# A change to a kernel

A Trainium2 kernel in raw Bass. Each change is traced through the code before it is run; then its result is given, and at the end why.

## The inputs

From the reference program:

~~~python
kernel_name = 'mk_vit_tower_cls_d4_tok_img768_r4_af86bf'
~~~

The reference program's inputs, by name, type and shape:

~~~text
x: float32 [64, 64, 64, 3]
cls_tok: float32 [1, 1, 192]
L0_tok_W: float32 [768, 192]
L0_tok_b: float32 [192]
L0_tok_pos_emb: float32 [16, 192]
L0_attn_qkv_w: float32 [576, 192]
L0_attn_qkv_b: float32 [576]
L0_attn_proj_w: float32 [192, 192]
L0_attn_proj_b: float32 [192]
L0_attn_q_norm_w: float32 [16]
L0_attn_k_norm_w: float32 [16]
L0_ffn_norm1_w: float32 [192]
L0_ffn_w_qkv: float32 [192, 1152]
L0_ffn_w_out: float32 [768, 192]
L0_ffn_norm2_w: float32 [192]
L0_ffn_w_router: float32 [192, 16]
L0_ffn_w_gate_up: float32 [16, 192, 768]
L0_ffn_w_down: float32 [16, 384, 192]
L1_attn_A_real: float32 [192, 64]
L1_attn_A_imag: float32 [192, 64]
L1_attn_B_mat: float32 [192, 64]
L1_attn_C_mat: float32 [192, 64]
L1_attn_log_delta: float32 [192]
L1_ffn_w1: float32 [768, 192]
L1_ffn_b1: float32 [768]
L1_ffn_alpha_w1: float32 [768]
L1_ffn_alpha_a1: float32 [192]
L1_ffn_w2: float32 [192, 768]
L1_ffn_b2: float32 [192]
L1_ffn_alpha_w2: float32 [192]
L1_ffn_alpha_a2: float32 [768]
L2_attn_qkv_w: float32 [576, 192]
L2_attn_qkv_b: float32 [576]
L2_attn_qkv_B: float32 [576, 192]
L2_attn_proj_w: float32 [192, 192]
L2_attn_proj_b: float32 [192]
L2_attn_proj_B: float32 [192, 192]
L2_ffn_moe0_W1: float32 [192, 768]
L2_ffn_moe0_b1: float32 [768]
L2_ffn_moe0_W2: float32 [768, 192]
L2_ffn_moe0_b2: float32 [192]
L2_ffn_A1_W: float32 [5, 192, 768]
L2_ffn_A1_b: float32 [5, 768]
L2_ffn_A2_W: float32 [5, 768, 192]
L2_ffn_A2_b: float32 [5, 192]
L2_ffn_G_W: float32 [6, 192, 2]
L2_ffn_mids: int32 [64]
L3_attn_sp_w: float32 [16, 192]
L3_attn_sp_b: float32 [16]
L3_attn_in_w: float32 [576, 192]
L3_attn_in_b: float32 [576]
L3_attn_out_w: float32 [192, 192]
L3_attn_out_b: float32 [192]
L3_attn_qw: float32 []
L3_ffn_Wg: float32 [192, 4]
L3_ffn_bg: float32 [4]
L3_ffn_W1: float32 [4, 192, 768]
L3_ffn_b1: float32 [4, 768]
L3_ffn_W2: float32 [4, 768, 192]
L3_ffn_b2: float32 [4, 192]
~~~

## The kernel

This version passes the check below. Parts that the changes do not touch are left out, as marked.

~~~python
from contextlib import ExitStack
import numpy as np
import concourse.bass as bass
from concourse import mybir
from concourse.alu_op_type import AluOpType as ALU
F32 = mybir.dt.float32
BF16 = mybir.dt.bfloat16
I32 = mybir.dt.int32
U32 = mybir.dt.uint32
ACT = mybir.ActivationFunctionType
AX_X = mybir.AxisListType.X
B = 64
# ... lines 13 to 20 left out
NC = 4
# ... lines 22 to 34 left out
EARLY = 6
# ... lines 36 to 46 left out
class Env:
# ... lines 48 to 59 left out
    def idle_products(self, n, bank, width=512):
        for _ in range(n):
            self.nc.tensor.matmul(self.ps[bank][:, 0:width], self.ident, self.con[:, 0:width], start=True, stop=True)
    def route_early(self, pe, router, src, bank, lo, hi):
        E = router.wr.shape[2]
        for t in range(lo, hi):
            for a in range(2):
                last = self.nc.tensor.matmul(self.ps[bank][:, 256 + t * E:256 + (t + 1) * E], src[:, a, t * 128:(t + 1) * 128], router.wr[:, a],
                                             start=a == 0, stop=a == 1)
        return last
# ... lines 70 to 78 left out
class Norm:
    def __init__(self, env, name, x, done, counts, var_banks=(1,) * NC, left=0):
        self.env, self.x, self.done, self.counts, self.var_banks = env, x, done, counts, list(var_banks)
# ... lines 82 to 90 left out
    def mean(self, pe, c):
        if c > 0:
            pe.wait_ge(self.centred, c)
        for v in range(c - 1, -1, -1):
            if self.var_banks[v] == self.mean_bank:
                pe.wait_ge(self.log_var, v + 1)
                break
        if c < self.kept:
            pe.wait_ge(self.done, self.counts[c])
        nc, env = self.env.nc, self.env
        for a in range(2):
            last = nc.tensor.matmul(env.ps[self.mean_bank][0:HD, 0:CW], env.mean_w, chunk(env.h, c)[:, a], start=a == 0, stop=a == 1)
        last.then_inc(self.mean_ready, 1)
    def centre(self, dve, c):
        nc, env = self.env.nc, self.env
# ... lines 106 to 109 left out
        nc, env = self.env.nc, self.env
# ... lines 111 to 115 left out
        nc, env = self.env.nc, self.env
# ... lines 117 to 125 left out
        nc, env = self.env.nc, self.env
# ... lines 127 to 133 left out
        nc, env = self.env.nc, self.env
# ... lines 135 to 137 left out
    def overlapped(self, first, second, engine, start, stop=NC, begun=False):
# ... lines 139 to 146 left out
        self.env, self.region, self.name, self.dram = env, region, name, dram
# ... lines 148 to 238 left out
        self.env, self.prm_dram, self.steps = env, dram["prm"], 0
# ... lines 240 to 348 left out
def stage_tokens(env, patches, w, pos, response, ahead=()):
    nc = env.nc
    with ExitStack() as ctx:
# ... lines 352 to 387 left out
        def _(pe):
            pe.wait_ge(w_in, 16)
            for c in range(NC):
# ... lines 391 to 399 left out
                else:
                    ln.mean(pe, c - 1)
# ... lines 402 to 404 left out
            env.idle_products(2, 0)
# ... lines 406 to 440 left out
def stage_narrow_attention(env, name, weights, rms=False, quantum=False, response=None, ahead=(), before=None, left=0, first_rms=None, router=None):
# ... lines 442 to 445 left out
    with ExitStack() as ctx:
# ... lines 447 to 494 left out
        if first_rms is not None:
            first_rms.bank, first_rms.ready_src = ps[3], ln.ready
        carried = range(before.kept, NC) if before is not None else ()
# ... lines 498 to 506 left out
        def _(pe):
# ... lines 508 to 545 left out
            def scores(g):
# ... lines 547 to 558 left out
                if quantum and g == 0:
                    env.idle_products(2, 7)
# ... lines 561 to 664 left out
                pe.wait_ge(wo_in, 32)
                states()
            project_k(0)
            for c in carried:
                before.mean(pe, c)
            if quantum:
                env.idle_products(1, 4)
                state_norms()
            project_q(0)
            for c in carried:
                before.var(pe, c)
            if rms:
                head_mean_square(0)
                head_mean_square(1)
            for m in range(2):
                project_v(0, m)
            if rms:
                head_mean_square(2)
                head_mean_square(3)
            env.idle_products(5 if rms else 2 if before is None else 1, 4)
            scores(0)
            if rms:
                env.idle_products(1, 1)
            for c in range(NC):
                more = c + 1 < NC
                turn_values(2 * c)
                if c >= 1:
                    ln.mean(pe, c - 1)
                scores(2 * c + 1)
                turn_values(2 * c + 1)
                if c >= 1:
                    ln.var(pe, c - 1)
                turn_weights(2 * c)
                if more:
                    project_k(c + 1)
                if not more and first_rms is not None:
                    first_rms.mean(pe, 0)
                elif not more:
                    env.idle_products(1, 2)
                weigh(2 * c)
                if rms and more:
                    head_mean_square(NT * (c + 1))
                turn_weights(2 * c + 1)
                if rms and more:
                    head_mean_square(NT * (c + 1) + 1)
                if more:
                    project_q(c + 1)
                elif first_rms is not None:
                    first_rms.mean(pe, 1)
                else:
                    env.idle_products(1, 2)
                weigh(2 * c + 1)
                if not more:
                    env.idle_products(1, 2)
                if rms and more:
                    head_mean_square(NT * (c + 1) + 2)
                turn_context(2 * c)
                if rms and more:
                    head_mean_square(NT * (c + 1) + 3)
                if more:
                    project_v(c + 1, 0)
                if quantum:
                    turn_fidelities(c)
                turn_context(2 * c + 1)
                if more:
                    project_v(c + 1, 1)
                    scores(2 * c + 2)
                else:
                    env.idle_products(1, 2)
                project_out(c)
            if not left:
                env.idle_products(1, 2)
                ln.mean(pe, L)
                if router is None:
                    env.idle_products(1, 2)
                else:
                    pe.wait_ge(router.small_in, 48)
                    pe.wait_ge(ln.ready, L)
                    env.route_early(pe, router, x, 3, 0, EARLY // 2)
                    env.idle_products(1, 2, 256)
# ... lines 745 to 751 stand in the diff
            def take(c, t):
                is_k, m = t < 2, t % 2
                n = NT * c + t
                act.wait_ge(k_proj if is_k else q_proj, 2 * c + m + 1)
                if c >= 2:
                    if is_k:
                        act.wait_ge(k_spread, 2 * (c - 1))
                    else:
                        act.wait_ge(scored, GPC * (c - 1))
                dst = (k if is_k else q)[:, c % 2, m, 0:CW]
                bias = cols(env, pre + ("_kb" if is_k else "_qb"))[0:HD, m:m + 1]
                nc.scalar.activation(dst, ps[2 + m][0:HD, 0:CW], ACT.Identity, bias=bias).then_inc(qk_evicted, 1)
                if rms:
                    act.wait_ge(qk_evicted, n + 1)
                    if n >= 2:
                        act.wait_ge(head_ms, n - 1)
                    nc.scalar.activation(rsq[:, n % 2], dst, ACT.Square).then_inc(head_sq, 1)
            def take_states():
                for m in range(2):
                    act.wait_ge(s_proj, m + 1)
                    nc.scalar.activation(st[:, m, 0:CW], ps[6 + m][:, 0:CW], ACT.Identity,
                                         bias=cols(env, name + ("_spb", "_spbx")[m])).then_inc(s_taken, 1)
                act.wait_ge(s_taken, 1)
                nc.scalar.activation(ssq[:], st[:, 0, 0:CW], ACT.Square).then_inc(s_squared, 1)
            def take_norms(n):
                if n == 0:
                    act.wait_ge(s_norm, 1)
                else:
                    act.wait_ge(s_factor, n)
                fn, arg = ((ACT.Ln, {"bias": tiny[:, 0:1]}), (ACT.Exp, {"scale": 0.5}),
                           (ACT.Ln, {"bias": tiny[:, 1:2]}), (ACT.Exp, {"scale": -1.0}))[n]
                nc.scalar.activation(srs[:], ps[5][:, 0:CW] if n == 0 else srs[:], fn, **arg).then_inc(s_factor, 1)
            def square_overlaps(g):
                act.wait_ge(scored, g + 1)
                if g >= 2:
                    act.wait_ge(fid_ready, g - 1)
                nc.scalar.activation(osq[:, g % 2].rearrange("p f e k -> p (f e k)"), ps[4][:, 2 * HN * N:2 * HN * N + 4 * N],
                                     ACT.Square, scale=HW ** 0.25).then_inc(ov_squared, 1)
            def head_rms(t):
                act.wait_ge(head_ms, t + 1)
                if t >= 2:
                    act.wait_ge(head_scaled, t - 1)
                nc.scalar.activation(rrs[:, t % 2], ps[0][0:HD, 0:CW], ACT.Ln, bias=env.rms_eps[0:HD, :]).then_inc(head_log, 1)
                act.wait_ge(head_log, t + 1)
                nc.scalar.activation(rrs[:, t % 2], rrs[:, t % 2], ACT.Exp, scale=-0.5).then_inc(head_rstd, 1)
            def take_values(g):
                for f in range(GI // 2):
                    n = g * FV + f
                    act.wait_ge(vt_ready, n + 1)
                    if g >= 2 and f == 0:
                        act.wait_ge(ctx_ready, g - 1)
                    nc.scalar.activation(vt[:, g % 2, 2 * f:2 * f + 2].rearrange("p i a f -> p (i a f)"),
                                         ps[5 + n % 2][0:HH * N, 0:4 * HD], ACT.Copy).then_inc(vt_evicted, 1)
                if quantum:
                    n = g * FV + FV - 1
                    act.wait_ge(vt_ready, n + 1)
                    if g >= 2:
                        act.wait_ge(o_proj, 2 * (g // GPC))
                    nc.scalar.activation(xt[:, g % 2].rearrange("p f a d -> p (f a d)"), ps[5 + n % 2][0:4 * N, 0:4 * HD],
                                         ACT.Copy).then_inc(vt_evicted, 1)
            def exponent(g):
                act.wait_ge(shifted, g + 1)
                nc.scalar.activation(p[:, g % 2], p[:, g % 2], ACT.Exp, scale=HW ** -0.5).then_inc(expd, 1)
            def take_weights(g):
                act.wait_ge(pt_ready, g + 1)
                if g >= 2:
                    act.wait_ge(ctx_ready, g - 1)
                nc.scalar.activation(pt[:, g % 2].rearrange("p a b -> p (a b)"), ps[7][0:HH * N, 0:512], ACT.Copy).then_inc(pt_evicted, 1)
            def take_fidelities(c):
                act.wait_ge(qt_ready, c + 1)
                if c >= 1:
                    act.wait_ge(o_proj, 2 * c)
                nc.scalar.activation(qt[:, :, :, 0:QR], ps[0][0:4 * N, :].rearrange("p (g f q) -> p g f q", g=GPC, f=2)[:, :, :, 0:QR],
                                     ACT.Copy).then_inc(qt_moved, 1)
            def take_context(g):
                c = g // GPC
                act.wait_ge(ct_turned, g + 1)
                if c >= 2:
                    act.wait_ge(o_proj, 2 * (c - 1))
                for a in range(2):
# ... lines 832 to 867 left out
            for c in range(NC):
# ... lines 869 to 881 left out
                if not more and first_rms is not None:
# ... lines 883 to 890 left out
                if not more and first_rms is not None:
                    first_rms.factor(act, 0)
                take_weights(2 * c + 1)
                if not more and first_rms is not None:
# ... lines 895 to 912 left out
        def _(pool):
# ... lines 914 to 918 left out
            if response is not None:
# ... lines 920 to 929 left out
        def _(dve):
# ... lines 931 to 1026 left out
            for c in range(NC):
                more = c + 1 < NC
                if response is not None and c == NC - 1:
# ... lines 1030 to 1045 left out
                if not more and first_rms is not None:
                    first_rms.scale(dve, 0)
                scale_context(2 * c + 1)
                if not more and first_rms is not None:
# ... lines 1050 to 1065 left out
class Rms:
    def __init__(self, env, name, src, dst, w, bank, ready_src=None, per_chunk=1, early=False):
        self.bank = env.ps[bank]
        new_sem = env.handed_sem if early else env.sem
        self.env, self.src, self.dst, self.w, self.ready_src, self.per_chunk = env, src, dst, w, ready_src, per_chunk
# ... lines 1071 to 1075 left out
    def square(self, act, c):
        nc, env = self.env.nc, self.env
        if self.ready_src is not None:
# ... lines 1079 to 1082 left out
    def mean(self, pe, c):
        nc, env = self.env.nc, self.env
        pe.wait_ge(self.squared, c + 1)
        if c > 0:
            pe.wait_ge(self.log_mean, c)
        for a in range(2):
            last = nc.tensor.matmul(self.bank[0:HD, 0:CW], env.mean_w, self.sq[:, c % 2, a], start=a == 0, stop=a == 1)
        last.then_inc(self.mean_ready, 1)
    def factor(self, act, c):
        nc, env = self.env.nc, self.env
# ... lines 1093 to 1104 left out
def stage_wide_attention(env, name, weights, n1, before, router, ahead=()):
    nc = env.nc
    x, x2, ps = env.x, env.x2, env.ps
# ... lines 1108 to 1114 left out
    with ExitStack() as ctx:
# ... lines 1116 to 1135 left out
        n1.bank, n1.ready_src = ps[0], before.ready
        before.mean_bank = before.var_banks[L] = 1
        n2 = Rms(env, name + "_n2", x, x2, cols(env, "n2w"), 1, added, 2)
        n2.sq, n2.rs = rsq2, rrs2
# ... lines 1140 to 1155 left out
        def _(pe):
            def project(c, t):
# ... lines 1158 to 1171 left out
                for a in range(2):
                    last = nc.tensor.matmul(ps[2 + t % 2][0:rows, 0:CW], w[:, a, at:at + rows],
                                            chunk(x2, c)[:, a], start=a == 0, stop=a == 1)
# ... lines 1175 to 1177 left out
                pe.wait_ge(turned, TQK * (c + 1))
                if g >= 1:
                    pe.wait_ge(masked, g)
                for i in range(GI):
                    i16 = (g % GPC) * GI + i
                    for e in range(2):
                        last = nc.tensor.matmul(ps[4 + e][0:R, i * KC:(i + 1) * KC], q[e * WD:(e + 1) * WD, c % 2, i16, :],
                                                k[e * WD:(e + 1) * WD, c % 2, :, i16 * N:(i16 + 1) * N], start=True, stop=True)
                last.then_inc(scored, 1)
            def bank(g, j):
                n = fill_of(g, j)
                if n >= 2:
                    pe.wait_ge(moved, n - 1)
                return ps[6 + n % 2]
            def turn_values(g):
                c = g // GPC
                pe.wait_ge(taken, NT * (c + 1))
                to = bank(g, 0)
                for i in range(GI):
                    last = nc.tensor.transpose(to[0:KS, i * WD:(i + 1) * WD],
                                               vs[:, c % 2, (g % GPC) * GI + i].rearrange("p g k -> p (g k)"), env.ident[0:WD, 0:WD])
                last.then_inc(filled, 1)
            def weigh(g, u):
                if u == 0:
                    pe.wait_ge(normed, g + 1)
                if u < 4:
                    to, e = bank(g, 1 + u), u % 2
                    for i in range(4):
                        last = nc.tensor.transpose(to[0:KS, i * R:(i + 1) * R],
                                                   p[:, g % 2, e, 4 * (u // 2) + i].rearrange("p g k -> p (g k)"), env.ident[0:R, 0:R])
                else:
                    j = u - 4
                    pe.wait_ge(moved, fill_of(g, 2 + 2 * j) + 1)
                    to = bank(g, 1 + u)
                    for i in range(4):
                        for e in range(2):
                            last = nc.tensor.matmul(to[e * WD:(e + 1) * WD, i * R:(i + 1) * R], vt[:, g % 2, 4 * j + i, :],
                                                    pt[:, g % 2, e, 4 * j + i, :], start=True, stop=True)
                last.then_inc(filled, 1)
            def project_out(c, parts):
                pe.wait_ge(moved, fill_of(GPC * c + GPC - 1, 6) + 1)
                for m in parts:
                    if c + 1 < NC:
                        pe.wait_ge(taken, NT * (c + 2))
                    else:
                        pe.wait_ge(added, 2 * (c - 1) + m + 1)
                    for j in range(JQ):
                        last = nc.tensor.matmul(ps[2 + m][0:HD, 0:CW], wo[:, j, m * HD:(m + 1) * HD], cx[:, c % 2, j],
                                                start=j == 0, stop=j == JQ - 1)
                    last.then_inc(out_ready, 1)
            pe.wait_ge(w_in, 64)
            for t in range(NT):
                project(0, t)
                if t == 1:
                    before.mean(pe, L)
                if t == 4:
                    before.var(pe, L)
                if t >= 1:
                    env.idle_products(1, 6, 256)
            scores(0)
            turn_values(0)
            for c in range(NC):
                more = c + 1 < NC
                if more:
                    project(c + 1, 0)
                else:
                    env.idle_products(1, 0)
                scores(2 * c + 1)
                turn_values(2 * c + 1)
                if c >= 1:
                    n2.mean(pe, c - 1)
                if not more:
                    env.idle_products(3, 0)
                if more:
                    project(c + 1, 1)
                if c + 2 < NC:
                    n1.mean(pe, c + 2)
                for u in range(6):
                    weigh(2 * c, u)
                    if more:
# ... lines 1258 to 1265 stand in the diff
                        project(c + 1, 8 + u)
                project_out(c, (0,))
                if more:
# ... lines 1269 to 1277 stand in the diff
                n = NT * c + t
                act.wait_ge(projected, n + 1)
                if t < TQK:
                    r = TQK * c + t
                    if r >= RB:
                        act.wait_ge(turned, r - RB + 1)
                    nc.scalar.activation(raw[:, r % RB], ps[2 + t % 2][:, 0:CW], ACT.Copy).then_inc(taken, 1)
                else:
                    if c >= 2 and t == TQK:
                        act.wait_ge(filled, fill_of(GPC * (c - 2) + GPC - 1, 0) + 1)
                    for v in range(2 if t == TQK else 1):
                        last = nc.scalar.activation(vs[:, c % 2, :, 2 * (t - TQK) + v, 0:N],
                                                    ps[2 + t % 2][v * WD:(v + 1) * WD, 0:CW].rearrange("p (i k) -> p i k", k=N), ACT.Copy)
                    last.then_inc(taken, 1)
            def take_values(g):
                n = fill_of(g, 0)
                act.wait_ge(filled, n + 1)
                if g >= 2:
                    act.wait_ge(filled, fill_of(g - 2, 6) + 1)
                nc.scalar.activation(vt[:, g % 2].rearrange("p i d -> p (i d)"), ps[6 + n % 2][0:KS, 0:GI * WD], ACT.Copy).then_inc(moved, 1)
            def exponent(g):
                act.wait_ge(shifted, g + 1)
                nc.scalar.activation(s[:], s[:], ACT.Exp, scale=WD ** -0.5).then_inc(expd, 1)
            def move_weighed(g, u):
                c, n = g // GPC, fill_of(g, 1 + u)
                act.wait_ge(filled, n + 1)
                if u < 4:
                    nc.scalar.activation(pt[:, g % 2, u % 2, 4 * (u // 2):4 * (u // 2) + 4].rearrange("p i r -> p (i r)"),
                                         ps[6 + n % 2][0:KS, 0:4 * R], ACT.Copy).then_inc(moved, 1)
                else:
                    if c >= 2:
                        act.wait_ge(out_ready, 2 * (c - 1))
                    o = ((g % GPC) * GI + 4 * (u - 4)) * N
                    nc.scalar.activation(cx[:, c % 2, :, o:o + 4 * N].rearrange("p j (i n) -> p i j n", n=N),
                                         ps[6 + n % 2][:, 0:4 * R].rearrange("p (i j n) -> p i j n", i=4, j=JQ), ACT.Copy).then_inc(moved, 1)
            act.preload_act_table_set("natural_log_exp_and_others")
            for t in range(NT):
                if t == TQK:
                    act.wait_ge(zeroed, 1)
                take(0, t)
                if t == 3:
                    before.square(act, L)
                if t == 5:
                    before.rstd(act, L)
            for c in range(NC):
                more = c + 1 < NC
                take_values(2 * c)
                exponent(2 * c)
                if c >= 1:
                    n2.square(act, c - 1)
                if more:
                    take(c + 1, 0)
                take_values(2 * c + 1)
                if c + 2 < NC:
                    n1.square(act, c + 2)
                if c >= 1:
                    n2.factor(act, c - 1)
                if more:
                    take(c + 1, 1)
                if c + 2 < NC:
                    n1.factor(act, c + 2)
                for u in range(6):
                    move_weighed(2 * c, u)
                    if more:
                        take(c + 1, 2 + u)
                    if u == 2:
                        exponent(2 * c + 1)
                for u in range(6):
                    move_weighed(2 * c + 1, u)
                    if more and 8 + u < NT:
                        take(c + 1, 8 + u)
            n2.square(act, NC - 1)
            n2.factor(act, NC - 1)
        @block.gpsimd
        def _(pool):
            pool.memset(vs[:, :, :, :, N:], 0.0).then_inc(zeroed, 1)
            def table(tab):
                return tab[:, None, :].broadcast_to([128, IC, N])
            def by_token(ap):
                return ap.rearrange("p (i n) -> p i n", n=N)
# ... lines 1358 to 1373 left out
        def _(dve):
# ... lines 1375 to 1427 left out
            for c in range(NC):
# ... lines 1429 to 1436 left out
                if c >= 1:
                    n2.scale(dve, c - 1)
# ... lines 1439 to 1455 left out
            n2.scale(dve, NC - 1)
            dve.wait_ge(n2.ready, 2 * NC)
def stage_routed_ffn(env, name, router, experts, src, E, K, TL, norm_out, load_experts=False, out=None):
    nc = env.nc
    ps = env.ps
    top2 = K == 2
# ... lines 1462 to 1464 left out
    FN = EF if top2 else FF
# ... lines 1466 to 1468 left out
    KU = [HD if top2 else HD + 1, HD]
    assert TL * RT >= T * K + E * (RT - 1) - RT + 1 and TL % 2 == 0
    with ExitStack() as ctx:
# ... lines 1472 to 1475 left out
        wr, wu, wd = router.wr, experts.wu, experts.wd
# ... lines 1477 to 1479 left out
        before = sb("before", [RT, NR + 1, E])
# ... lines 1481 to 1483 left out
        WIDTH = D if top2 else 2 * D
        LISTS = 2 if top2 else 1
# ... lines 1486 to 1494 left out
        if top2:
# ... lines 1496 to 1499 left out
            second = sb("second", [RT, TL])
            spare = xtok[:, 1].rearrange("p t d -> p (t d)")
            listed = spare[:, 0:K * NR * LISTS * TL].rearrange("p (k t l i) -> p k t l i", k=K, t=NR, l=LISTS)
            here = spare[:, K * NR * LISTS * TL:K * NR * (LISTS + 1) * TL].rearrange("p (k t i) -> p k t i", k=K, t=NR)
            at_lane = experts.wd[:, E - 4:E].rearrange("p e j d -> p (e j d)").rearrange("p (k t r) -> p k t r", k=K, t=NR)
        else:
            bg, b2 = router.bg, router.b2
            rest = sb("rest", [RT, TL, D])
            listed, here, at_lane = sb("listed", [RT, K, NR, LISTS, TL]), sb("here", [RT, K, NR, TL]), sb("at_lane", [RT, K, NR, RT])
        x_rows, y_rows, AT = env.x_rows[name], env.y_rows if top2 else out, TL * RT
        small_in, w_in = router.small_in, experts.w_in
        routed, exp_in, exp_out, chain = (sem(n) for n in ("routed", "logits_shifted", "logits_exp", "router_steps"))
        zeroed, prefix_ready, rank_ready, lanes_ready, tiles_ready = (
            sem(n) for n in ("zeroed", "prefix_ready", "rank_ready", "lanes_ready", "tiles_ready"))
        xt_ready, xt_moved, rows_out = sem("xt_ready"), sem("xt_moved"), sem("rows_out")
        early_read = sem("early_read")
        lists_ready, taken_ready, listed_read = sem("lists_ready"), sem("taken_ready"), sem("listed_read")
        w_ready = sem("w_ready")
        x_in, y_out = [sem("x0_in"), sem("x1_in")], [sem("y0_out"), sem("y1_out")]
        x_turned, x_moved, up_ready, acted, hid_ready, h_turned, h_moved, down_ready, y_moved = (
            sem(n) for n in ("x_turned", "x_moved", "up_ready", "acted", "hid_ready", "hid_turned", "hid_moved", "down_ready", "y_moved"))
        y_back = [sem(f"y{b}_back") for b in range(-(-NR // 2))]
        numbered, row_taken = sem("numbered"), sem("row_taken")
        out_turned, added, ones_ready, summed = sem("out_turned"), sem("added"), sem("ones_ready"), sem("summed")
        ln = Norm(env, name + "_ln", env.x, added, [-(-(c + 1) * CW // RT) for c in range(NC)], var_banks=(1, 6, 7, 1), left=2 if norm_out else 0)
        assert ln.counts == [3, 5, 7, 9] and NR == 9
        block = ctx.enter_context(nc.Block())
        def rows(t):
            return LAST if t == NR - 1 else RT
        def wait(eng, s, value):
            if not isinstance(value, int) or value > 0:
                eng.wait_ge(s, value)
        def tiles_loop(eng, body):
            for i in range(2):
                body(i, i, 2)
            with eng.Fori(1, TL // 2 - 2) as it:
                for u in range(2):
                    body(it * 2 + u, u, 2)
            for i in range(TL - 4, TL):
                body(i, i % 2, min(2, TL - 1 - i))
        def i_half(i, p):
            return i // 2 if isinstance(i, int) else (i - p) // 2
        def read_back(eng, k):
            for b in range(-(-NR // 2)):
                t, n = 2 * b, min(2, NR - 2 * b)
                at = AT + k * T + t * RT
                if rows(t) == RT:
                    eng.dma_start(yb[k][:, t:t + n], y_rows[at:at + n * RT, :].rearrange("(t p) d -> p t d", p=RT)).then_inc(y_back[b], 16)
                else:
                    eng.dma_start(yb[k][0:LAST, t], y_rows[at:at + LAST, :]).then_inc(y_back[b], 16)
        @block.sync
        def _(sp):
            FIRST = 7
            if load_experts:
                experts.load(sp, range(FIRST))
            for e in range(min(E, FIRST)):
                sp.wait_ge(w_in[e], 32)
                sp.sem_inc(w_ready, 1)
            if load_experts:
                for p in range(2):
                    sp.wait_ge(x_in[p], 16)
            for e in range(FIRST, E):
                experts.load(sp, range(e, e + 1))
                sp.wait_ge(w_in[e], 32)
                sp.sem_inc(w_ready, 1)
            for p in range(2):
                sp.wait_ge(y_out[p], 16 * (TL // 2))
            if norm_out:
                read_back(sp, 0)
        @block.tensor
        def _(pe):
            pe.wait_ge(small_in, 16 if top2 else 48)
            for t in range(EARLY, NR):
                for a in range(2):
                    last = nc.tensor.matmul(ps[7][0:rows(t), t * E:(t + 1) * E], src[:, a, t * RT:t * RT + rows(t)], wr[:, a], start=a == 0, stop=a == 1)
            last.then_inc(routed, 1)
            pe.wait_ge(early_read, 1)
            for t in range(NR):
                for a in range(2):
                    o = (t % 2) * D + a * HD
# ... lines 1580 to 1586 stand in the diff
            nc.tensor.matmul(ps[6][:, NR * E:(NR + 1) * E], env.ones, before[:, NR], start=True, stop=True).then_inc(rank_ready, 1)
            for t in range(0 if top2 else NR):
                if t % 2 == 0:
                    pe.wait_ge(xt_moved, t // 2 + 1)
                for a in range(2):
                    o = (t % 2) * D + a * HD
# ... lines 1593 to 1599 stand in the diff
                    n = k * NR + t
                    if n % 3 == 0:
                        pe.wait_ge(lanes_ready, n // 3 + 1)
                    last = nc.tensor.matmul(ps[5][:, 0:LISTS * TL], at_lane[0:rows(t), k, t],
                                            listed[0:rows(t), k, t].rearrange("p l i -> p (l i)"), start=n == 0, stop=n == K * NR - 1)
            last.then_inc(lists_ready, 1)
            def turn_x(i, p):
                pe.wait_ge(x_in[p], i_half(i, p) * 16 + 16)
                wait(pe, x_moved, i)
                for a in range(2):
                    last = nc.tensor.transpose(ps[0][0:HD, a * RT:(a + 1) * RT], xs[:, p, a * HD:(a + 1) * HD], env.ident)
                last.then_inc(x_turned, 1)
            def expert(i):
                return pe.value_load(tile_expert[0:1, bass.ds(i, 1)], min_val=0, max_val=E - 1)
            def up(i, p):
                e = expert(i)
                pe.wait_ge(w_ready, e + 1)
                pe.wait_ge(x_moved, i + 1)
                for u in range(2):
                    if top2:
                        wait(pe, hid_ready if u else acted, i - 1)
                    else:
                        wait(pe, acted, i * 2 + (u - 3))
                    for a in range(2):
                        last = nc.tensor.matmul(ps[2 + 2 * p + u][:, 0:BW], xf[0:KU[a], p, a],
                                                wu[0:KU[a], bass.ds(e, 1), a, u * BW:(u + 1) * BW].rearrange("p e f -> p (e f)"),
                                                start=a == 0, stop=a == 1)
                    last.then_inc(up_ready, 1)
            def turn_hidden(i, p):
                for f in range(HF):
                    n = i * HF + f
                    if top2:
                        pe.wait_ge(hid_ready, i + 1)
                    else:
                        pe.wait_ge(acted, n + 1)
                    wait(pe, h_moved, n - 1)
                    for j in range(3):
                        last = nc.tensor.transpose(ps[(1, 6)[(p * HF + f) % 2]][:, j * RT:(j + 1) * RT],
                                                   hid[:, p, f * BW + j * 128:f * BW + (j + 1) * 128], env.ident)
                    last.then_inc(h_turned, 1)
            def down(i, p):
                e = expert(i)
                pe.wait_ge(h_moved, i * HF + HF)
                wait(pe, y_moved, i)
                for j in range(NH):
                    last = nc.tensor.matmul(ps[7][:, 0:D], hidt[:, p, j], wd[:, bass.ds(e, 1), j, :].rearrange("p e f -> p (e f)"),
                                            start=j == 0, stop=j == NH - 1)
                last.then_inc(down_ready, 1)
            def turn_out(t):
                pe.wait_ge(summed, t // 2 + 1)
                if t >= 4:
                    pe.wait_ge(added, t - 3)
                n = rows(t)
                for a in range(2):
                    last = nc.tensor.transpose(ps[2 + t % 4][0:HD, a * RT:a * RT + n], yb[0][0:n, t, a * HD:(a + 1) * HD], env.ident[0:n, 0:n])
                last.then_inc(out_turned, 1)
            pe.wait_ge(tiles_ready, 1)
# ... lines 1657 to 1663 stand in the diff
            def body(i, p, ahead):
                if ahead >= 1:
                    up(i + 1, 1 - p)
                turn_hidden(i, p)
                if ahead >= 2:
                    turn_x(i + 2, p)
                if not isinstance(i, int) or i >= 1:
                    down(i - 1, 1 - p)
            tiles_loop(pe, body)
            down(TL - 1, 1)
            if norm_out:
                env.idle_products(6, 3)
                for t in range(5):
                    turn_out(t)
                    if t % 2:
                        env.idle_products(1, 7, width=256)
                ln.mean(pe, 0)
                turn_out(5)
                turn_out(6)
                ln.mean(pe, 1)
                ln.var(pe, 0)
                turn_out(7)
                turn_out(8)
                ln.var(pe, 1)
                env.idle_products(2, 3)
        @block.scalar
        def _(act):
            PAIRS = -(-NR // 2)
            def move_rows(b, h):
                act.wait_ge(xt_ready, h * PAIRS + b + 1)
                n = rows(2 * b)
                w = min(2, NR - 2 * b)
                nc.scalar.activation(xtok[0:n, 0, 2 * b:2 * b + w, h * D:(h + 1) * D], ps[1 + b][0:n, 0:w * D].rearrange("p (t d) -> p t d", d=D), ACT.Copy)\
                    .then_inc(xt_moved, 1)
            def rows_to_dram(b):
                act.wait_ge(xt_moved, (0 if top2 else PAIRS) + b + 1)
                t, w = 2 * b, min(2, NR - 2 * b)
                at = 1 + t * RT
                if rows(t) == RT:
                    act.dma_start(x_rows[at:at + w * RT, :].rearrange("(t p) d -> p t d", p=RT), xtok[:, 0, t:t + w]).then_inc(rows_out, 16)
                else:
                    act.dma_start(x_rows[at:at + LAST, :], xtok[0:LAST, 0, t]).then_inc(rows_out, 16)
            move_rows(0, 0)
            if top2:
                act.wait_ge(exp_in, 1)
                nc.scalar.activation(pr[:], pr[:], ACT.Exp).then_inc(exp_out, 1)
            for b in range(1, PAIRS):
                move_rows(b, 0)
            if not top2:
                for b in range(PAIRS):
                    move_rows(b, 1)
            act.preload_act_table_set("silu_and_others" if top2 else "gelu_and_others")
            for b in range(PAIRS):
                rows_to_dram(b)
            def move_x(i, p):
                act.wait_ge(x_turned, i + 1)
                wait(act, up_ready, i * 2 - 2)
                nc.scalar.activation(xf[0:HD, p].rearrange("p a r -> p (a r)"), ps[0][0:HD, 0:2 * RT], ACT.Copy).then_inc(x_moved, 1)
            def nonlinear(i, p):
                for u in range(1 if top2 else 2):
                    act.wait_ge(up_ready, i * 2 + (u + 1))
                    if top2:
                        wait(act, hid_ready, i - 1)
                        nc.scalar.activation(gs[:, p], ps[2 + 2 * p][:, 0:BW], ACT.Silu).then_inc(acted, 1)
                    else:
                        wait(act, h_turned, i * HF - HF)
                        nc.scalar.activation(hid[:, p, u * BW:(u + 1) * BW], ps[2 + 2 * p + u][:, 0:BW], ACT.Gelu).then_inc(acted, 1)
            def move_hidden(i, p):
                for f in range(HF):
                    act.wait_ge(h_turned, i * HF + (f + 1))
                    wait(act, down_ready, i - 1)
                    nc.scalar.activation(hidt[:, p, 3 * f:3 * f + 3].rearrange("p j r -> p (j r)"),
                                         ps[(1, 6)[(p * HF + f) % 2]][:, 0:BW], ACT.Copy).then_inc(h_moved, 1)
            move_x(0, 0)
            move_x(1, 1)
            nonlinear(0, 0)
            def body(i, p, ahead):
                if ahead >= 1:
                    nonlinear(i + 1, 1 - p)
                move_hidden(i, p)
# ... lines 1744 to 1753 left out
        def _(pool):
            pool.memset(lg[:], 0.0).then_inc(zeroed, 1)
            if not top2:
# ... lines 1757 to 1761 left out
            def take_x(i):
                p = i % 2
                if i >= 2:
                    pool.wait_ge(x_turned, i - 1)
                    if not top2:
# ... lines 1767 to 1780 left out
        def _(dve):
# ... lines 1782 to 1792 left out
            early = ps[0 if top2 else 3][:, 256:512]
            for lo, hi, n, bank in ((0, EARLY, RT, early), (EARLY, NR - 1, RT, ps[7]), (NR - 1, NR, LAST, ps[7])):
                if lo == EARLY:
                    dve.wait_ge(routed, 1)
                logits = bank[0:n, lo * E:hi * E].rearrange("p (t e) -> p t e", e=E)
                if top2:
# ... lines 1799 to 1806 left out
            if top2:
# ... lines 1808 to 1834 left out
            if top2:
# ... lines 1836 to 1856 left out
            if top2:
# ... lines 1858 to 1864 left out
            if top2:
# ... lines 1866 to 1876 left out
            if top2:
# ... lines 1878 to 1884 left out
            if top2:
# ... lines 1886 to 1899 left out
            def move_y(i, p):
                dve.wait_ge(down_ready, i + 1)
                wait(dve, y_out[p], i_half(i, p) * 16)
                if top2:
# ... lines 1904 to 1907 left out
            if top2:
# ... lines 1909 to 1912 left out
            def body(i, p, ahead):
                if top2 and ahead >= 1:
# ... lines 1915 to 1917 left out
                if not top2 and ahead >= 2:
# ... lines 1919 to 1951 left out
def stage_convolution(env, name, quant, before, ahead=()):
# ... lines 1953 to 1958 left out
    with ExitStack() as ctx:
# ... lines 1960 to 1981 left out
        def _(pe):
# ... lines 1983 to 2008 left out
            before.mean(pe, 2)
            convolve(0, work[:10])
            before.mean(pe, 3)
# ... lines 2012 to 2015 left out
            ln.mean(pe, 0)
# ... lines 2017 to 2020 left out
            ln.mean(pe, 1)
            for n in range(2):
                turn_weights(n)
            ln.mean(pe, 2)
# ... lines 2025 to 2027 left out
            ln.mean(pe, 3)
            ln.var(pe, 2)
            env.idle_products(1, 7)
# ... lines 2031 to 2141 left out
def stage_quantised_ffn(env, name, weights):
# ... lines 2143 to 2146 left out
    with ExitStack() as ctx:
# ... lines 2148 to 2162 left out
        def _(pe):
# ... lines 2164 to 2181 left out
            env.idle_products(2, 7)
            for f in range(NF):
                up(0, f)
                env.idle_products(1, 7, 256)
            for c in range(NC):
                if c + 1 < NC:
                    for f in range(HALF):
                        up(c + 1, f)
                    env.idle_products(1, 7, 256)
                if c >= 1:
                    ln.mean(pe, c - 1)
                down(c, 0)
                if c + 1 < NC:
                    env.idle_products(1, 7, 256)
                    for f in range(HALF, NF):
                        up(c + 1, f)
                    env.idle_products(1, 7, 256)
# ... lines 2199 to 2201 left out
            env.idle_products(2, 1)
# ... lines 2203 to 2282 left out
def stage_class_ffn(env, name, weights, before, ahead=()):
# ... lines 2284 to 2292 left out
    with ExitStack() as ctx:
# ... lines 2294 to 2311 left out
        before.var_banks[L] = 1
# ... lines 2313 to 2321 left out
        def _(pe):
# ... lines 2323 to 2341 left out
            before.mean(pe, L)
            up(0, range(2))
            before.var(pe, L)
            env.idle_products(3, 6)
# ... lines 2346 to 2379 left out
            env.idle_products(1, 3)
            ln.mean(pe, 0)
            env.idle_products(1, 3)
            ln.mean(pe, 1)
            ln.var(pe, 0)
            env.idle_products(1, 3)
            ln.mean(pe, 2)
            ln.var(pe, 1)
            env.idle_products(1, 3)
            ln.mean(pe, 3)
            ln.var(pe, 2)
            ln.var(pe, 3)
            env.idle_products(4, 3)
# ... lines 2393 to 2500 left out
    earlier = np.triu(np.ones((128, 128), np.float32), 1)
# ... lines 2502 to 2514 left out
    return [("earlier", earlier), ("valid", valid), ("lane_no", lane_no), ("tile_no", tile_no), ("row_no", row_no), ("slot_no", slot_no), ("expert_no", expert_no), ("same_tile", same_tile), ("same_expert", same_expert), ("ones", ones), ("image_mask", image_mask), ("conj", conj), ("slot_sum", slot_sum), ("cos", cos), ("sin", sin), ("causal", causal),
            ("mean_w", mean_w), ("head_mask", head_mask), ("head_mean", head_mean), ("ident", ident)]
def build(nc, d, out, con_at, con_n):
    ctx = ExitStack()
    with ctx:
        env = Env(nc, ctx)
        env.h = env.sb("h", [HD, 2, T])
        env.h4 = env.h[:, :, :].rearrange("p a (b n) -> p a b n", n=N)
        env.x = env.sb("x", [HD, 2, T])
        env.x2 = env.sb("x2", [HD, 2, T])
        env.taps = env.sb("taps", [HD, 2, N])
        env.sq = env.sb("ln_sq", [HD, 2, 2, CW])
        env.rs = env.sb("ln_rs", [HD, 2, CW])
        env.ln_eps = env.sb("ln_eps", [128, 1])
        env.rms_eps = env.sb("rms_eps", [128, 1])
        env.vec = env.sb("vec", [128, d["vec"].shape[1]])
        env.vec_dram = d["vec"]
        env.vec_in = env.keep_sem("vec_in")
        env.con = env.sb("con", [128, con_n])
        env.con_dram = d["con"]
        env.con_in = env.keep_sem("con_in")
# ... lines 2536 to 2538 left out
        env.mean_w, env.head_mask, env.head_mean, env.ident = con("mean_w", HD), con("head_mask", HD), con("head_mean", HD), con("ident", 128)
        env.ones, env.image_mask, env.conj = con("ones", 128), con("image_mask", 128), con("conj", 128)
        env.slot_sum = con("slot_sum", 128)
        env.earlier, env.valid, env.tile_no = con("earlier", 128), con("valid", 128), con("tile_no", 128)
        env.row_no, env.slot_no, env.expert_no = con("row_no", 128), con("slot_no", 128), con("expert_no", 128)
        env.lane_no = con("lane_no", 128)
        env.same_tile, env.same_expert = con("same_tile", 128), con("same_expert", 128)
        env.x_rows = {"moe": nc.dram_tensor("moe_x_rows", (1 + T, D), F32).ap(),
                      "f3": nc.dram_tensor("f3_x_rows", (1 + T, 2 * D), F32).ap()}
        env.y_rows = nc.dram_tensor("y_rows", (MOE_TILES * 128 + 2 * T, D), F32).ap()
        env.row_zero = env.keep_sem("row_zero")
        env.cos, env.sin, env.causal = con("cos", 128), con("sin", 128), con("causal", QH // 2 * N)
        env.psall = ctx.enter_context(nc.psum_tensor("banks", [128, 8, 512], F32))
        env.ps = [env.psall[:, i, :] for i in range(8)]
# ... lines 2553 to 2555 left out
        with ExitStack() as region:
# ... lines 2557 to 2562 left out
            n1 = Rms(env, "g0_n1", env.x, env.x2, cols(env, "n1w"), 0, early=True)
# ... lines 2564 to 2568 left out
        with ExitStack() as region:
            experts = ExpertWeights(env, region, "moe", of("moe"))
            last = stage_routed_ffn(env, "moe", moe_router, experts, env.x2, NE, 2, MOE_TILES, norm_out=True, load_experts=True)
            env.end_stage()
        with ExitStack() as region:
# ... lines 2574 to 2586 left out
            with ExitStack() as inner:
                f3_router = RouterWeights(env, inner, "f3_router", of("f3"))
                f3 = ExpertWeights(env, inner, "f3", of("f3"))
                stage_narrow_attention(env, "a3", a3, quantum=True, ahead=[f3_router, f3], router=f3_router)
# ... lines 2591 to 2662 left out
~~~

## The check

Each version is built for the chip and then run in the instruction-level simulator with its race detector on. The run must end, and the outputs must be finite and agree with the reference within bounds. A version can fail by a data race, a semaphore race, a deadlock, NaN or inf, wrong values, a read of memory that it has not written, or a refusal by the build. The simulator fills memory that was never written with NaN and refuses most reads of bytes that still belong to an earlier tile.

## Change 1, to the kernel above

~~~diff
--- before.py
+++ after.py
@@ -745,7 +745,7 @@
                 ln.var(pe, L)
             if router is not None:
                 env.route_early(pe, router, x, 3, EARLY // 2, EARLY)
-            env.idle_products(2, 2)
+            env.idle_products(2 if router is None else 1, 2)
         @block.scalar
         def _(act):
             pre = name
@@ -1258,8 +1258,9 @@
                         project(c + 1, 2 + u)
                 if not more:
                     pe.wait_ge(router.small_in, 16)
+                    env.idle_products(1, 0)
                     pe.wait_ge(n2.ready, 2 * c)
-                    env.route_early(pe, router, x2, 0, 0, EARLY)
+                    env.route_early(pe, router, x2, 0, 0, 2)
                 for u in range(6):
                     weigh(2 * c + 1, u)
                     if more and 8 + u < NT:
@@ -1269,9 +1270,10 @@
                     scores(2 * c + 2)
                     turn_values(2 * c + 2)
                 project_out(c, (1,))
+            env.route_early(pe, router, x2, 0, 2, 4)
+            n2.mean(pe, NC - 1)
+            env.route_early(pe, router, x2, 0, 4, EARLY)
             env.idle_products(1, 6)
-            n2.mean(pe, NC - 1)
-            env.idle_products(3, 6)
         @block.scalar
         def _(act):
             def take(c, t):
@@ -1580,7 +1582,7 @@
                     last = nc.tensor.transpose(ps[1 + t // 2][0:rows(t), o:o + HD], src[:, a, t * RT:t * RT + rows(t)], env.ident[0:HD, 0:HD])
                 if t % 2 or t == NR - 1:
                     last.then_inc(xt_ready, 1)
-            env.idle_products(3 if top2 else 1, 0)
+            env.idle_products(6 if top2 else 0, 0)
             pe.wait_ge(prefix_ready, 1)
             nc.tensor.matmul(ps[6][:, 0:NR * E], env.earlier, chosen[:].rearrange("p t e -> p (t e)"), start=True, stop=False)
             nc.tensor.matmul(ps[6][:, 0:NR * E], env.ones, before[:, 0:NR].rearrange("p t e -> p (t e)"), start=False, stop=True)
@@ -1593,7 +1595,7 @@
                     last = nc.tensor.transpose(ps[1 + t // 2][0:rows(t), o:o + HD], env.h[:, a, t * RT:t * RT + rows(t)], env.ident[0:HD, 0:HD])
                 if t % 2 or t == NR - 1:
                     last.then_inc(xt_ready, 1)
-            env.idle_products(6 if top2 else 2, 0)
+            env.idle_products(6 if top2 else 1, 0)
             pe.wait_ge(xt_moved, (1 if top2 else 2) * -(-NR // 2))
             for k in range(K):
                 for t in range(NR):
@@ -1657,7 +1659,7 @@
             pe.wait_ge(listed_read, 1)
             if not top2:
                 pe.wait_ge(ones_ready, 1)
-            env.idle_products(3, 3)
+            env.idle_products(6 if top2 else 3, 3)
             turn_x(0, 0)
             turn_x(1, 1)
             up(0, 0)
~~~

### Trace

1. The diff, hunk by hunk.
 a. Narrow attention tail: `idle_products` on bank 2 drops from two to one when a router is given.
 b. Wide attention, last trip (c = 3): one added idle product on bank 0 before `pe.wait_ge(n2.ready, 2 * c)`, and `route_early` there covers t = 0..1 in place of 0..5.
 c. Wide attention tail: `route_early` 2..3, then `n2.mean(pe, 3)`, then `route_early` 4..5, then one idle product on bank 6. The three trailing idle products on bank 6 go.
 d. Routed FFN: idle products on bank 0 become 6 (moe) or 0 (f3).
 e. Routed FFN: the later bank 0 idle products become 6 or 1.
 f. Routed FFN: idle products on bank 3 become 6 or 3.

2. Hunk a. The neighbours are `route_early(pe, router, x, 3, EARLY // 2, EARLY)`, which writes bank 3, and the end of the tensor block. An idle product carries no `then_inc`, so removing one takes away no count. The other bank 2 idle product remains at the same place. Nothing depends on how many there are.

3. Hunk b, the new idle product. It writes `self.ps[0][:, 0:512]` with start and stop both True. Could it destroy routing logits already stored in columns 256 and up of bank 0? At c = 3 the PE order is: one idle on bank 0, `scores(7)`, `turn_values(7)`, `n2.mean(pe, 2)` on bank 1, three idles on bank 0, `weigh(6, 0..5)`, the new idle, then `route_early`. The first logits come after it. No later line in this stage's PE program writes bank 0: `weigh` uses 6 and 7, `project_out` 2 and 3, `n2.mean` bank 1, the tail idle bank 6. The logits survive.

4. Does another engine read bank 0 while that idle runs, a bank collision? `n1.bank = ps[0]`, and ACT reads it in `n1.factor`. The last `n1.mean` is chunk 3, issued at c = 1 (c + 2 = 3). ACT issues `n1.factor(act, 3)` in its trip c = 1. The PE at c = 3 has passed `weigh(6, u)`, which needs `normed` of group 6, and hence softmax work on chunk 3. ACT's `exponent(6)` stands in its trip 3, behind `n1.factor` on its in-order queue. The skill page on PSUM says ScalarE's queue is strict FIFO, so the `n1` read is behind that chain. Only PE touches bank 0 by then.

5. Accumulation flags. Each t in `route_early` has a = 0 with start and a = 1 with stop, adjacent. The start clears the bank's bits but not its data, as the Trainium skill's PSUM page states; a finished t keeps its numbers. Splitting 0..5 into 0..1, 2..3, 4..5 opens no two groups in the bank at once. `n2.mean` between the calls uses bank 1, a separate zero region.

6. Source bytes of the moved routes. `pe.wait_ge(n2.ready, 2 * c)` is 6 at c = 3, and DVE ends on `n2.ready, 2 * NC` = 8, hence two per chunk: chunks 0, 1 and 2 are scaled. The asserted counts `[3, 5, 7, 9]` are ceil((c+1)·CW/128); the third being 7 puts 3·CW above 768. t = 5 reads tokens 640 to 767, inside the first three chunks. `n2.scale(dve, 3)` writes only tokens from 3·CW on, so the late `route_early(4, 6)`, concurrent with it, reads disjoint columns of `x2`. The weights `router.wr` were waited for by `small_in` 16 earlier on the same PE queue. These later calls need no further wait.

7. Does moving `n2.mean(pe, 3)` make a cycle? It waits for `squared` 4 and `log_mean` 3. ACT issues `n2.square(act, 3)` after all its `move_weighed` calls, which need `filled` from PE's weighs, all earlier. `added` depends on `project_out(3, ...)`, also earlier. `log_mean` 3 comes from `n2.factor(2)` in ACT's trip 3. Nothing ACT awaits sits behind the mean in PE order except the mean itself. The cycle suspicion is refuted.

8. The new visibility question: are the logits t = 4..5 complete before DVE reads them in the moe stage? In the old order they preceded `n2.mean`, whose `mean_ready` increment led through ACT to DVE. The skill page on the tensor engine says MATMULs complete in program order, so that chain covered them. Now t = 4..5 and one idle product come after the last increment. DVE's first pass over `early` (lo = 0) prints no PE wait; `routed` is awaited only at lo == EARLY. Lines 1782 to 1792 and `end_stage` are left out. The order therefore rests on the block boundary. The printed narrow attention gives evidence: `route_early(..., 3, EARLY // 2, EARLY)` comes after its last `ln.var`, carries no increment, and is followed only by idles, yet the same DVE loop reads bank 3 in f3. That checked program needs the boundary to order unsignalled matmuls; moe's stage stands across a block boundary of the same kind. No printed line shows a fault, though the exact drain line is unseen.

9. Hunk c, bank 6. The remaining idle product follows `project_out(3, (1,))`, whose wait is `moved >= fill_of(7, 6) + 1`, the last fill of the stage. ACT has finished reading banks 6 and 7. Fewer idles lose no count.

10. Hunk d. In moe the six bank 0 idles come after `pe.wait_ge(early_read, 1)`, and `early` is `ps[0][:, 256:512]`. Where that increment is made is left out, but the three idles already relied on it; three more begin no earlier. The x transposes fill banks 1 to 5, so bank 0 holds nothing live. In f3 zero idles give `range(0)`; `idle_products` returns nothing, and `last` is not used after it.

11. Hunks e and f. Bank 0 in f3 merely gets one less write. Bank 3 in moe: its transposes of t = 4 and 5 were read by ACT's `move_rows(2, 0)`, and PE has passed `xt_moved` 5 before the lists, so the reader is done. The next writer is `up` on bank 3, on PE itself. Six writes instead of three change only time.

12. Forecast: no certain fault. The riskiest new access is DVE's read of logits t = 4..5 in bank 0, closed by the stage boundary rather than a semaphore, as step 8 sets out; the input reads close on `pe.wait_ge(n2.ready, 2 * c)`. The version is expected to pass.

Verdict before the run: it passes the check (chance of passing: 92 in 100).

### Result

The version passed the check.

## Why change 1 passed

A near version failed with a data race:

~~~text
PsumBankConflict: PSUM bank conflict (core 0): PE WRITE(banks) and the earlier Activation READ(banks) both use PSUM bank 6, partitions 0-31, and nothing orders them: the earlier instruction is Activation instruction #288 and engine PE is only synchronized with Activation instructions through #287.
Prior Instruction I-2908 : ACT Activation wait:S[g0_out_ready]>=4 out=[dt.float32@g0_cx_set+1632:[[3264, 128], [17, 4], [272, 6], [1, 17]]] in=[dt.float32@banks_set+3072:[[4096, 128], [1, 408]], 0, 1, 0] func=ActivationFunctionType.Copy  update:S[g0_moved]++1
[cut]
~~~

From that version to this one:

~~~diff
--- before.py
+++ after.py
@@ -1259,7 +1259,7 @@
                 if not more:
                     pe.wait_ge(router.small_in, 16)
+                    env.idle_products(1, 0)
                     pe.wait_ge(n2.ready, 2 * c)
                     env.route_early(pe, router, x2, 0, 0, 2)
-                    env.idle_products(1, 6)
                 for u in range(6):
                     weigh(2 * c + 1, u)
~~~

The place most easily broken is the filler product before the early routing at c = 3. The near version instead placed `env.idle_products(1, 6)` after the routing there, with no wait on `moved` since the ones in `weigh(6, 5)`. Its message names an Activation read of bank 6: input offset 3072 = 6·512, and output offset 1632 = 6·272, so c % 2 = 1 with no further offset, and the wait `g0_out_ready` >= 4 = 2·(c − 1) gives c = 3. That is `move_weighed(6, 4)`. PE was synchronized only through #287, because `bank` waits `moved, n - 1`, which covers fill n−2 and not the fill just before n; #288 was uncovered. The rule is from the message and the PSUM page: two engines need an order for one bank and quadrant.

`env.idle_products(1, 0)` writes bank 0 instead. Its last Activation reader, `n1.factor(act, 3)`, is issued in ACT's trip 1. ACT is strict FIFO, and PE has waited on `moved` values from later ACT copies, so that read is done. No early logits are in bank 0 yet, since `route_early(pe, router, x2, 0, 0, 2)` follows. The tail's `env.idle_products(1, 6)` is safe because `project_out(3, ...)` waits `moved` past `fill_of(7, 6)`, so every bank 6 read is covered. Whether the chip is clean was not run.

The trace in hindsight. The forecast was right. Step 4 decided it: the added product's bank has no live reader, as the last `n1.factor` precedes the waited chain. Step 9 did the same for the tail's bank 6. One sentence of step 3 is false as written: later lines of this stage's PE program do write bank 0, namely the calls `env.route_early(pe, router, x2, 0, 2, 4)` and `env.route_early(pe, router, x2, 0, 4, EARLY)`. They write other columns, and their start clears bits but not data, as step 5 says, so the earlier logits survive all the same. Step 8 named the riskiest access as the logits t = 4..5 with no increment behind them; it rested on the left-out block end, and the pass settles in the simulator that the next stage's read is ordered. Step 10 leaned on the left-out increment of `early_read`, and the pass settles that likewise. The trace treated the choice of bank for the new filler as an ordinary check, though the near run shows it was the sharp one.

To carry over. When a filler matmul is added between uses of rotating PSUM banks, find the last reader of its bank and check that an earlier wait on the PE queue covers that very read, since a two-bank rotation wait leaves the newest fills uncovered.
